# Segment sums of the weighted layers: plain message groups get their own PSUM columns and carry the neighbour count and gate sum in two extra columns

A Trainium2 kernel in raw Bass, reviewed for correctness before it was run.

## The reference

~~~python
import numpy as np
import jax
import jax.numpy as jnp
def _softmax(x, axis=-1):
    return jax.nn.softmax(x, axis=axis)
def _gelu(x):
    return jax.nn.gelu(x, approximate=True)
def _silu(x):
    return jax.nn.silu(x)
def _sigmoid(x):
    return jax.nn.sigmoid(x)
def _layernorm(x, axis=-1, eps=1e-05):
    m = jnp.mean(x, axis=axis, keepdims=True)
    v = jnp.var(x, axis=axis, keepdims=True)
    return (x - m) / jnp.sqrt(v + eps)
def _scatter_add(tgt, idx, src, axis=0):
    return tgt.at[idx].add(src)
def _segment_sum(src, seg, n):
    return jax.ops.segment_sum(src, seg, n)
kernel_name = 'mk_gnn_preln_d4_gnn_r32_a7e525'
def setup_inputs(seed: int=0):
    np.random.seed(seed)
    _w = jnp.asarray
    def _rec_inputs():
        import jax
        import jax.numpy as jnp
        _gk = jax.random.key(seed)
        x = -0.000202 + 1 * jax.random.normal(jax.random.fold_in(_gk, 1), (3125, 64), jnp.float32)
        _s = jax.random.randint(jax.random.fold_in(_gk, 2), (50000,), 0, 3125, jnp.int32)
        _d = jax.random.randint(jax.random.fold_in(_gk, 3), (50000,), 0, 3125, jnp.int32)
        _loop = jnp.arange(3125, dtype=jnp.int32)
        src = jnp.concatenate([_s, _d, _loop])
        dst = jnp.concatenate([_d, _s, _loop])
        _o = jnp.argsort(dst, stable=True)
        src = src[_o]
        dst = dst[_o]
        edge_attr_16 = 0.000196303 + 1.00016 * jax.random.normal(jax.random.fold_in(_gk, 11), (103125, 16), jnp.float32)
        edge_weight1 = jax.random.uniform(jax.random.fold_in(_gk, 13), (103125, 1), jnp.float32, 0.0, 0.999999)
        return (x, src, dst, edge_attr_16, edge_weight1)
    x, src, dst, edge_attr_16, edge_weight1 = _rec_inputs()
    def _L0_gnn_setup():
        import jax, jax.numpy as jnp
        import numpy as np
        N_NODES = 3125
        N_EDGES = 50000
        D_IN = 64
        D_OUT = 64
        def _gcn_block(x, edge_index, edge_w, W, b, gamma, beta):
            n = x.shape[0]
            xw = x @ W
            loop = jnp.arange(n, dtype=edge_index.dtype)
            src = jnp.concatenate([edge_index[0], loop])
            dst = jnp.concatenate([edge_index[1], loop])
            w = jnp.concatenate([edge_w, jnp.ones((n,), dtype=x.dtype)])
            deg = jax.ops.segment_sum(w, dst, num_segments=n)
            dinv = jnp.where(deg > 0, jax.lax.rsqrt(deg), 0.0)
            norm = dinv[src] * w * dinv[dst]
            msg = xw[src] * norm[:, None]
            agg = jax.ops.segment_sum(msg, dst, num_segments=n)
            h = agg + b
            mu = jnp.mean(h, axis=-1, keepdims=True)
            var = jnp.mean(jnp.square(h - mu), axis=-1, keepdims=True)
            hn = (h - mu) * jax.lax.rsqrt(var + 1e-05) * gamma + beta
            return jax.nn.gelu(hn, approximate=False)
        key = jax.random.key(seed)
        ks = jax.random.split(key, 5)
        x = jax.random.normal(ks[0], (N_NODES, D_IN), dtype=jnp.float32)
        edge_index = jax.random.randint(ks[1], (2, N_EDGES), 0, N_NODES, dtype=jnp.int64)
        edge_attr = jax.random.uniform(ks[2], (N_EDGES, 1), dtype=jnp.float32)
        W = jax.random.normal(ks[3], (D_IN, D_OUT), dtype=jnp.float32) * (1.0 / np.sqrt(D_IN))
        b = jnp.zeros((D_OUT,), dtype=jnp.float32)
        gamma = jnp.ones((D_OUT,), dtype=jnp.float32)
        beta = jnp.zeros((D_OUT,), dtype=jnp.float32)
        return {'x': x, 'edge_index': edge_index, 'edge_attr': edge_attr, 'W': W, 'b': b, 'gamma': gamma, 'beta': beta}
    _L0_gnn_all = _L0_gnn_setup()
    _L0_gnn_in = {k: v for k, v in _L0_gnn_all.items() if k in ('W', 'b', 'gamma', 'beta')}
    del _L0_gnn_all
    def _L1_gnn_setup():
        import jax, jax.numpy as jnp
        import numpy as np
        N_NODES = 3125
        N_EDGES = 50000
        IN_DIM = 64
        OUT_DIM = 64
        def _gcn_conv(x, edge_index, W, b):
            n = x.shape[0]
            loop = jnp.arange(n, dtype=edge_index.dtype)
            src = jnp.concatenate([edge_index[0], loop])
            dst = jnp.concatenate([edge_index[1], loop])
            deg = jax.ops.segment_sum(jnp.ones_like(src, dtype=x.dtype), dst, num_segments=n)
            dinv = jax.lax.rsqrt(jnp.maximum(deg, 1.0))
            norm = dinv[src] * dinv[dst]
            h = x @ W
            msg = h[src] * norm[:, None]
            out = jax.ops.segment_sum(msg, dst, num_segments=n)
            return out + b
        key = jax.random.key(seed)
        k1, k2, k3, k4, k5, k6 = jax.random.split(key, 6)
        x = jax.random.normal(k1, (N_NODES, IN_DIM), dtype=jnp.float32)
        edge_index = jax.random.randint(k2, (2, N_EDGES), 0, N_NODES, dtype=jnp.int64)
        s = 1.0 / np.sqrt(IN_DIM)
        W = jax.random.uniform(k3, (IN_DIM, OUT_DIM), minval=-s, maxval=s, dtype=jnp.float32)
        b = jax.random.uniform(k4, (OUT_DIM,), minval=-s, maxval=s, dtype=jnp.float32)
        W_lin = jax.random.uniform(k5, (IN_DIM, OUT_DIM), minval=-s, maxval=s, dtype=jnp.float32)
        b_lin = jax.random.uniform(k6, (OUT_DIM,), minval=-s, maxval=s, dtype=jnp.float32)
        return {'x': x, 'edge_index': edge_index, 'W': W, 'b': b, 'W_lin': W_lin, 'b_lin': b_lin}
    _L1_gnn_all = _L1_gnn_setup()
    _L1_gnn_in = {k: v for k, v in _L1_gnn_all.items() if k in ('W', 'b', 'W_lin', 'b_lin')}
    del _L1_gnn_all
    def _L2_gnn_setup():
        import jax, jax.numpy as jnp
        import numpy as np
        N_NODES = 3125
        N_EDGES = 50000
        D_IN = 64
        D_OUT = 64
        EDGE_DIM = 16
        key = jax.random.key(seed)
        ks = jax.random.split(key, 6)
        x = jax.random.normal(ks[0], (N_NODES, D_IN), dtype=jnp.float32)
        edge_index = jax.random.randint(ks[1], (2, N_EDGES), 0, N_NODES, dtype=jnp.int64)
        edge_feature = jax.random.normal(ks[2], (N_EDGES, EDGE_DIM), dtype=jnp.float32)
        W_edge = jax.random.normal(ks[3], (EDGE_DIM, 1), dtype=jnp.float32) * (1.0 / np.sqrt(EDGE_DIM))
        b_edge = jnp.zeros((1,), dtype=jnp.float32)
        W_node = jax.random.normal(ks[4], (D_OUT, D_IN), dtype=jnp.float32) * (1.0 / np.sqrt(D_IN))
        b_node = jnp.zeros((D_OUT,), dtype=jnp.float32)
        return {'x': x, 'edge_index': edge_index, 'edge_feature': edge_feature, 'W_edge': W_edge, 'b_edge': b_edge, 'W_node': W_node, 'b_node': b_node}
    _L2_gnn_all = _L2_gnn_setup()
    _L2_gnn_in = {k: v for k, v in _L2_gnn_all.items() if k in ('W_edge', 'b_edge', 'W_node', 'b_node')}
    del _L2_gnn_all
    def _L3_gnn_setup():
        import jax, jax.numpy as jnp
        import numpy as np
        N_NODES = 3125
        N_EDGES = 1250000
        D_IN = 64
        D_HID = 64
        D_OUT = 64
        def sage_conv(x, edge_index, w_l, b_l, w_r):
            src, dst = (edge_index[0], edge_index[1])
            n = x.shape[0]
            msg_sum = jax.ops.segment_sum(x[src], dst, num_segments=n)
            deg = jax.ops.segment_sum(jnp.ones((src.shape[0],), x.dtype), dst, num_segments=n)
            mean = msg_sum / jnp.maximum(deg, 1.0)[:, None]
            return mean @ w_l + b_l + x @ w_r
        key = jax.random.key(seed)
        ks = jax.random.split(key, 8)
        x = jax.random.normal(ks[0], (N_NODES, D_IN), dtype=jnp.float32)
        edge_index = jax.random.randint(ks[1], (2, N_EDGES), 0, N_NODES, dtype=jnp.int64)
        s1 = 1.0 / np.sqrt(D_IN)
        s2 = 1.0 / np.sqrt(D_HID)
        w1_l = jax.random.uniform(ks[2], (D_IN, D_HID), jnp.float32, -s1, s1)
        w1_r = jax.random.uniform(ks[3], (D_IN, D_HID), jnp.float32, -s1, s1)
        b1 = jax.random.uniform(ks[4], (D_HID,), jnp.float32, -s1, s1)
        w2_l = jax.random.uniform(ks[5], (D_HID, D_OUT), jnp.float32, -s2, s2)
        w2_r = jax.random.uniform(ks[6], (D_HID, D_OUT), jnp.float32, -s2, s2)
        b2 = jax.random.uniform(ks[7], (D_OUT,), jnp.float32, -s2, s2)
        return {'x': x, 'edge_index': edge_index, 'w1_l': w1_l, 'b1': b1, 'w1_r': w1_r, 'w2_l': w2_l, 'b2': b2, 'w2_r': w2_r}
    _L3_gnn_all = _L3_gnn_setup()
    _L3_gnn_in = {k: v for k, v in _L3_gnn_all.items() if k in ('w1_l', 'b1', 'w1_r', 'w2_l', 'b2', 'w2_r')}
    del _L3_gnn_all
    return {'x': x, 'src': src, 'dst': dst, 'edge_attr_16': edge_attr_16, 'edge_weight1': edge_weight1, 'L0_gnn_W': _L0_gnn_in['W'], 'L0_gnn_b': _L0_gnn_in['b'], 'L0_gnn_gamma': _L0_gnn_in['gamma'], 'L0_gnn_beta': _L0_gnn_in['beta'], 'L1_gnn_W': _L1_gnn_in['W'], 'L1_gnn_b': _L1_gnn_in['b'], 'L1_gnn_W_lin': _L1_gnn_in['W_lin'], 'L1_gnn_b_lin': _L1_gnn_in['b_lin'], 'L2_gnn_W_edge': _L2_gnn_in['W_edge'], 'L2_gnn_b_edge': _L2_gnn_in['b_edge'], 'L2_gnn_W_node': _L2_gnn_in['W_node'], 'L2_gnn_b_node': _L2_gnn_in['b_node'], 'L3_gnn_w1_l': _L3_gnn_in['w1_l'], 'L3_gnn_b1': _L3_gnn_in['b1'], 'L3_gnn_w1_r': _L3_gnn_in['w1_r'], 'L3_gnn_w2_l': _L3_gnn_in['w2_l'], 'L3_gnn_b2': _L3_gnn_in['b2'], 'L3_gnn_w2_r': _L3_gnn_in['w2_r']}
def reference(x, src, dst, edge_attr_16, edge_weight1, L0_gnn_W, L0_gnn_b, L0_gnn_gamma, L0_gnn_beta, L1_gnn_W, L1_gnn_b, L1_gnn_W_lin, L1_gnn_b_lin, L2_gnn_W_edge, L2_gnn_b_edge, L2_gnn_W_node, L2_gnn_b_node, L3_gnn_w1_l, L3_gnn_b1, L3_gnn_w1_r, L3_gnn_w2_l, L3_gnn_b2, L3_gnn_w2_r):
    import jax
    import jax.numpy as jnp
    def _L0_gnn_ref(x, edge_index, edge_attr, W, b, gamma, beta):
        import jax, jax.numpy as jnp
        import numpy as np
        N_NODES = 3125
        N_EDGES = 50000
        D_IN = 64
        D_OUT = 64
        def _gcn_block(x, edge_index, edge_w, W, b, gamma, beta):
            n = x.shape[0]
            xw = x @ W
            loop = jnp.arange(n, dtype=edge_index.dtype)
            src = jnp.concatenate([edge_index[0], loop])
            dst = jnp.concatenate([edge_index[1], loop])
            w = jnp.concatenate([edge_w, jnp.ones((n,), dtype=x.dtype)])
            deg = jax.ops.segment_sum(w, dst, num_segments=n)
            dinv = jnp.where(deg > 0, jax.lax.rsqrt(deg), 0.0)
            norm = dinv[src] * w * dinv[dst]
            msg = xw[src] * norm[:, None]
            agg = jax.ops.segment_sum(msg, dst, num_segments=n)
            h = agg + b
            mu = jnp.mean(h, axis=-1, keepdims=True)
            var = jnp.mean(jnp.square(h - mu), axis=-1, keepdims=True)
            hn = (h - mu) * jax.lax.rsqrt(var + 1e-05) * gamma + beta
            return jax.nn.gelu(hn, approximate=False)
        edge_w = jnp.squeeze(edge_attr, axis=-1)
        return _gcn_block(x, edge_index, edge_w, W, b, gamma, beta)
    def _L1_gnn_ref(x, edge_index, W, b, W_lin, b_lin):
        import jax, jax.numpy as jnp
        import numpy as np
        N_NODES = 3125
        N_EDGES = 50000
        IN_DIM = 64
        OUT_DIM = 64
        def _gcn_conv(x, edge_index, W, b):
            n = x.shape[0]
            loop = jnp.arange(n, dtype=edge_index.dtype)
            src = jnp.concatenate([edge_index[0], loop])
            dst = jnp.concatenate([edge_index[1], loop])
            deg = jax.ops.segment_sum(jnp.ones_like(src, dtype=x.dtype), dst, num_segments=n)
            dinv = jax.lax.rsqrt(jnp.maximum(deg, 1.0))
            norm = dinv[src] * dinv[dst]
            h = x @ W
            msg = h[src] * norm[:, None]
            out = jax.ops.segment_sum(msg, dst, num_segments=n)
            return out + b
        return _gcn_conv(x, edge_index, W, b) + (x @ W_lin + b_lin)
    def _L2_gnn_ref(x, edge_index, edge_feature, W_edge, b_edge, W_node, b_node):
        import jax, jax.numpy as jnp
        import numpy as np
        N_NODES = 3125
        N_EDGES = 50000
        D_IN = 64
        D_OUT = 64
        EDGE_DIM = 16
        gate = jax.nn.sigmoid(edge_feature @ W_edge + b_edge)[:, 0]
        xp = x @ W_node.T + b_node
        row = edge_index[0]
        col = edge_index[1]
        num_nodes = x.shape[0]
        msg = gate[:, None] * xp[col]
        summed = jax.ops.segment_sum(msg, row, num_segments=num_nodes)
        cnt = jax.ops.segment_sum(jnp.ones((row.shape[0],), dtype=xp.dtype), row, num_segments=num_nodes)
        out = summed / jnp.maximum(cnt, 1.0)[:, None]
        return out
    def _L3_gnn_ref(x, edge_index, w1_l, b1, w1_r, w2_l, b2, w2_r):
        import jax, jax.numpy as jnp
        import numpy as np
        N_NODES = 3125
        N_EDGES = 1250000
        D_IN = 64
        D_HID = 64
        D_OUT = 64
        def sage_conv(x, edge_index, w_l, b_l, w_r):
            src, dst = (edge_index[0], edge_index[1])
            n = x.shape[0]
            msg_sum = jax.ops.segment_sum(x[src], dst, num_segments=n)
            deg = jax.ops.segment_sum(jnp.ones((src.shape[0],), x.dtype), dst, num_segments=n)
            mean = msg_sum / jnp.maximum(deg, 1.0)[:, None]
            return mean @ w_l + b_l + x @ w_r
        h = jax.nn.relu(sage_conv(x, edge_index, w1_l, b1, w1_r))
        return sage_conv(h, edge_index, w2_l, b2, w2_r)
    edge_index = jnp.stack([src, dst])
    h = jnp.maximum(_layernorm(x, axis=-1), 0.0)
    x = x + _L0_gnn_ref(h, edge_index, edge_weight1, L0_gnn_W, L0_gnn_b, L0_gnn_gamma, L0_gnn_beta)
    h = jnp.maximum(_layernorm(x, axis=-1), 0.0)
    x = x + _L1_gnn_ref(h, edge_index, L1_gnn_W, L1_gnn_b, L1_gnn_W_lin, L1_gnn_b_lin)
    h = jnp.maximum(_layernorm(x, axis=-1), 0.0)
    x = x + _L2_gnn_ref(h, edge_index, edge_attr_16, L2_gnn_W_edge, L2_gnn_b_edge, L2_gnn_W_node, L2_gnn_b_node)
    h = jnp.maximum(_layernorm(x, axis=-1), 0.0)
    x = x + _L3_gnn_ref(h, edge_index, L3_gnn_w1_l, L3_gnn_b1, L3_gnn_w1_r, L3_gnn_w2_l, L3_gnn_b2, L3_gnn_w2_r)
    return x
_drawn_inputs = setup_inputs
def setup_inputs(seed=0):
    import zlib
    import numpy as np
    out = dict(_drawn_inputs(seed))
    spreads = {'L0_gnn_b': (0.0, 0.1),
     'L0_gnn_gamma': (1.0, 0.2),
     'L0_gnn_beta': (0.0, 0.1),
     'L2_gnn_b_node': (0.0, 0.1)}
    factors = {}
    for name, (base, spread) in spreads.items():
        noise = np.random.default_rng([zlib.crc32(name.encode()), seed]).standard_normal(out[name].shape)
        drawn = base * np.exp(spread * noise) if base else spread * noise
        out[name] = jnp.asarray(drawn.astype(out[name].dtype))
    for name, factor in factors.items():
        out[name] = (out[name] * factor).astype(out[name].dtype)
    return out
~~~

## The kernel before

This version passed the check below.

Parts that the change does not touch are left out, as marked.

~~~python
import concourse.bass as bass
from concourse import mybir
from contextlib import ExitStack
N = 3125
F = 64
E = 103125
EDGE_F = 16
P = 128
T = -(-N // P)
TAIL = N - (T - 1) * P
C = -(-E // P)
E_TAIL = E - (P - 1) * C
B = T * T
HALF = P
ROWS2 = 2 * HALF * B
ROWS = ROWS2 + HALF * T
CH = 2 * B + T
G = 13
GROUPS = C // G
assert GROUPS * G == C and GROUPS % 2 == 0
K = 2 * T + 1
QUADS = -(-K // 4)
KP = 4 * QUADS
MSG_QUADS = [2, 2, 2, 2, 1, 2, 1, 1]
assert sum(MSG_QUADS) == QUADS
NG = len(MSG_QUADS)
FIRST = [4 * sum(MSG_QUADS[:g]) for g in range(NG + 1)]
SPLIT = (1, 3, 5, 7)
PLAIN = [g for g in range(NG) if g not in SPLIT]
TC = T + 1
AHEAD = 2 * NG
RING = 5
assert T % RING == 0 and T % 2 == 1
FAR = 1.0e6
EPS = 1e-5
f32, bf16, f16, i32 = mybir.dt.float32, mybir.dt.bfloat16, mybir.dt.float16, mybir.dt.int32
ALU = mybir.AluOpType
ACT = mybir.ActivationFunctionType
AX = mybir.AxisListType
def gnn(nc, x, src, dst, edge_attr, edge_w, w0, b0, gamma, beta, w1, b1, wlin, blin,
        wedge, bedge, wnode, bnode, w3l, b3, w3r, w4l, b4, w4r, out, slots, count_table, rows_table, added_table,
        marks_table, fields_table):
    ctx = ExitStack()
    with ctx:
        def sb(name, shape, dt=f32):
            return ctx.enter_context(nc.sbuf_tensor(name, shape, dt))
        def sem(name):
            return ctx.enter_context(nc.semaphore(name))
# ... lines 49 to 53 left out
        key = work[:, 5 * C:6 * C + 1]
        sum_f = work[:, 0:2 * 1024].rearrange("p (r e) -> p r e", r=2)
        gat_t = work[:, 2048:2048 + 1024].bitcast(bf16).rearrange("p (r e) -> p r e", r=2)
        split_msg = work[:, 3072:3072 + 1536].bitcast(bf16).rearrange("p (r n c f) -> p r n c f", r=2, n=3, f=F)
# ... lines 58 to 61 left out
        TH = sorting[:, 0:2 * T * 2 * F].bitcast(f32).rearrange("p (t f) -> p t f", t=T)
        scratch = sb("scratch", [P, 2 * B], bf16)
        junk = scratch[:, :].rearrange("p (r b) -> p r b", r=2)
        added_rows = TH[:, :, 0:F]
        added_sums = scratch[:, 0:4 * T].bitcast(f32).rearrange("p (t f) -> p t f", f=2)
        edge_row = sb("edge_row", [1, F + 2])
        edge_dst = sb("edge_dst", [1, 1], i32)
        left_over = sb("left_over", [P, 1])
        left_b = sb("left_b", [P, 1], bf16)
        left_i = sb("left_i", [P, 1], i32)
        before = sb("before", [P, P], bf16)
        after = sb("after", [P, P], bf16)
        ones = sb("ones", [P, P], bf16)
        pos = sb("pos", [P, 4, G])
        place = sb("place", [P, 2, G], i32)
        pay = sb("pay", [P, 2, G, 4])
        slot = sb("slot", [P, CH, 4])
        cnt_out = slot[:, :, :].rearrange("p c f -> p (c f)")[:, 0:TC * P].bitcast(bf16).rearrange(
            "p (r n) -> p r n", r=2)
        msg = [slot[:, :, :].rearrange("p c f -> p (c f)")[:, TC * P + 512 * n:TC * P + 512 * (n + 1)] for n in range(3)]
        assert TC * P + 3 * 512 <= 4 * CH
        near = [sb("near_src", [P, T, KP], bf16), sb("near_dst", [P, T, KP], bf16)]
        far = [sb("far_src", [P, T, KP], bf16), sb("far_dst", [P, T, KP], bf16)]
        wgt = [sb("wgt_src", [P, T, KP]), sb("wgt_dst", [P, T, KP])]
        wparts = sb("wparts", [P, T, KP, 4], bf16)
        iota_f = sb("iota_f", [P, P], f16)
        iota_4 = sb("iota_4", [P, P, 4], bf16)
        iota_p = sb("iota_p", [P, 1])
        ident_h = sb("ident_h", [P, P], bf16)
        ident_f = sb("ident_f", [P, P])
        OH = QUADS * P * 4
        big = sb("big", [P, 2 * OH])
        attr = big[:, 0:C * EDGE_F].rearrange("p (c f) -> p c f", f=EDGE_F)
        oh = big[:, :].bitcast(bf16).rearrange("p (r s q l c) -> p r s q l c", r=2, s=2, q=QUADS, c=4)
        cnt_in = big[:, 0:RING * TC * P // 2].bitcast(bf16).rearrange("p (r n) -> p r n", r=RING)
        X = sb("X", [P, T, F])
        H = TH[:, :, F:2 * F]
        V = sb("V", [P, T, F])
        U = sb("U", [P, T, F])
        msg.append(U[:, :, :].rearrange("p t f -> p (t f)")[:, 0:512])
        marks = U[:, :, :].rearrange("p t f -> p (t f)")[0:1, 0:C].bitcast(i32)
        agg = sb("agg", [P, T, F + 4])
        sq = agg[:, :, 0:F]
        tmp_i = agg[:, :, :].rearrange("p t f -> p (t f)")[:, 0:C].bitcast(i32)
        parts = sb("parts", [P, T, 3, F], bf16)
        stat = sb("stat", [P, 4, T])
        deg = sb("deg", [P, T, 4])
        wsum = sb("wsum", [P, T])
        gsum = sb("gsum", [P, T])
        dinv = sb("dinv", [P, 2, T])
        icnt = sb("icnt", [P, 2, T])
        wedge_b = sb("wedge_b", [P, EDGE_F])
        bedge_b = sb("bedge_b", [P, 1])
        WS = sb("WS", [P, 5, F])
        bias = sb("bias", [P, 7, F])
        wn = sb("wn", [F, F])
        counts = [ctx.enter_context(nc.psum_tensor(f"counts{a}", [P, 2, 512], f32)) for a in range(2)]
        turned_oh = [ctx.enter_context(nc.psum_tensor(f"turned_oh{a}", [P, 1024], bf16)) for a in range(2)]
        acc = [ctx.enter_context(nc.psum_tensor(f"acc{a}", [P, 512], f32)) for a in range(2)]
        tiles = gat = turn = [counts[0][:, 0, :], counts[0][:, 1, :]]
# ... lines 122 to 195 left out
        PRESET = 1
        SRC, DST = 0, 1
        WEIGHTED = {0: DST, 2: SRC}
        COUNTED = (1, 3, 4)
        HALVES = ((0, T // 2), (T // 2, T))
        NQ = -(-T // 4)
        def slot_parts():
            yield (slot[:, 0:2 * B, :].rearrange("p (q b) f -> p q (b f)", q=2),
                   slots[0:ROWS2, :].rearrange("(q p b) f -> p q (b f)", q=2, p=P))
            yield (slot[:, 2 * B:CH, :].rearrange("p b f -> p (b f)"),
                   slots[ROWS2:ROWS, :].rearrange("(p b) f -> p (b f)", p=P))
        def in_pairs(eng, body):
# ... lines 208 to 210 left out
        def flow(eng, *stages):
            def one_tile(o, j, first=False):
                for g in range(NG):
                    for lag, f in stages:
                        tiles_back = -((g - lag) // NG)
                        if not (first and tiles_back):
                            f(o - tiles_back, (j + tiles_back) % 2, (g - lag) % NG)
            one_tile(0, 0, first=True)
            with eng.Fori(0, T // 2) as it:
                one_tile(2 * it + 1, 1)
                one_tile(2 * it + 2, 0)
            for g in range(max(lag for lag, f in stages)):
                for lag, f in stages:
                    if g < lag:
                        f(T - 1, 0, NG + g - lag)
        def tile(ap, o):
            return ap[:, bass.ds(o, 1)]
        block = ctx.enter_context(nc.Block())
        @block.sync
        def _(sp):
# ... lines 231 to 241 left out
            sp.dma_start(X[0:TAIL, T - 1, :], x[(T - 1) * P:N, :]).then_inc(nodes_in, 16)
            for l, (top, bottom) in enumerate(((w0, None), (w1, wlin), (None, None), (w3l, w3r), (w4l, w4r))):
                if top is not None:
                    sp.dma_start(WS[0:F, l, :], top).then_inc(weights_in, 16)
# ... lines 246 to 253 left out
            for here, there in slot_parts():
                sp.dma_start(here, there).then_inc(sorted_in, 16)
            def send(os):
                for o, j in os:
# ... lines 258 to 278 left out
        WEIGHTS = 16 * (7 + 2 + 7)
        @block.gpsimd
        def _(pool):
# ... lines 282 to 288 left out
            pool.iota(iota_4[:, :, :], [[1, P], [0, 4]], base=0, channel_multiplier=0,
                      allow_small_or_imprecise_dtypes=True).then_inc(iotas, 1)
            pool.memset(slot[:, :, 0:2], -1.0).then_inc(iotas, 1)
            pool.memset(slot[:, :, 2:4], 0.0).then_inc(iotas, 1)
            pool.wait_ge(iotas, 7)
            for s, (here, there) in enumerate(slot_parts()):
                pool.dma_start(there, here).then_inc(scattered[s], 16)
            for side in range(2):
                pool.memset(near[side][:, :, :], -1.0)
# ... lines 298 to 318 left out
            def link(ins):
                steps[0] += 1
                ins.then_inc(fix_step, 1)
                pool.wait_ge(fix_step, steps[0])
            def move(to, here, **how):
                moves[0] += 1
                pool.dma_start(to, here, **how).then_inc(fix_moved, 16)
                pool.wait_ge(fix_moved, 16 * moves[0])
            def again(*sems):
# ... lines 328 to 331 left out
            def by_tile(table):
                return table[1:T * P + 1, :].rearrange("(t p) f -> p t f", p=P)
            def add_edges(side, weight, rows):
                link(pool.memset(edge_row[:, :], 1.0))
                link(pool.memset(added_rows, 0.0))
# ... lines 337 to 341 left out
                with pool.Fori(0, P) as p:
# ... lines 343 to 345 left out
                    with pool.Fori(0, C) as c:
                        marked = pool.value_load(marks[0:1, bass.ds(c, 1)], min_val=0, max_val=N)
                        with pool.If(marked > 0):
# ... lines 349 to 354 left out
                            if rows is not None:
                                pool.dma_start(edge_row[0:1, 0:F], rows_table[bass.ds(there, 1), :]).then_inc(edge_in, 16)
                            pool.wait_ge(edge_in, 16 if rows is None else 32)
                            if l in WEIGHTED:
                                pool.tensor_tensor(edge_row[0:1, 0:F], edge_row[0:1, 0:F],
# ... lines 360 to 394 left out
        def _(act):
# ... lines 396 to 416 left out
            act.wait_ge(wn_turned, 1)
            act.copy(WS[0:F, 2, :], acc[1][0:F, 0:F]).then_inc(wn_ready, 1)
            squares()
            root(0)
            def block_part(o, j, g):
# ... lines 422 to 427 left out
                if g == NG - 1:
                    act.copy(tile(deg, o), acc[j][:, 0:4]).then_inc(deg_read, 1)
            act.sem_inc(block_sent, AHEAD)
            flow(act, (0, block_part))
# ... lines 432 to 434 left out
            for l in range(5):
# ... lines 436 to 442 left out
                if l in WEIGHTED:
# ... lines 444 to 459 left out
                    def high(o, j, g):
                        if g in SPLIT:
# ... lines 462 to 465 left out
                            act.copy(split_msg[:, SPLIT.index(g) % 2, 0, 0:w, :].rearrange("p c f -> p (c f)"),
                                     msg[g % 4][:, 0:w * F]).then_inc(high_made, 1)
                    def middle(o, j, g):
                        if g in SPLIT:
                            w = min(K, FIRST[g + 1]) - FIRST[g]
                            act.wait_ge(rest_made, (weighted * T + o) * len(SPLIT) + SPLIT.index(g) + 1)
                            act.copy(split_msg[:, SPLIT.index(g) % 2, 1, 0:w, :].rearrange("p c f -> p (c f)"),
                                     msg[g % 4][:, 0:w * F]).then_inc(middle_made, 1)
                    flow(act, (2, turned_copy), (6, summing_rows), (5, middle), (4, high))
                    weighted += 1
# ... lines 476 to 491 left out
        def _(dve):
            steps_done = [0]
            roots, squares = [0], [0]
            def link(ins):
                steps_done[0] += 1
                ins.then_inc(dve_step, 1)
                dve.wait_ge(dve_step, steps_done[0])
            def rows(ap, width=F):
                return ap.unsqueeze(2).to_broadcast([P, ap.shape[1], width])
            def root():
# ... lines 502 to 504 left out
            def normed(a, summed_up=False):
                if not summed_up:
                    link(dve.tensor_reduce(stat[:, 0, :], a, AX.X, ALU.add))
                link(dve.tensor_scalar(stat[:, 0, :], stat[:, 0, :], -1.0 / F, None, ALU.mult))
                for lo, hi in HALVES:
                    ins = dve.tensor_tensor(V[:, lo:hi, :], a[:, lo:hi, :], rows(stat[:, 0, lo:hi]), ALU.add)
                    ins.then_inc(centred, 1)
                for lo, hi in HALVES:
                    squares[0] += 1
                    dve.wait_ge(squared, squares[0])
                    ins = dve.tensor_reduce(stat[:, 1, lo:hi], sq[:, lo:hi, :], AX.X, ALU.add)
                link(ins)
                dve.tensor_scalar(stat[:, 1, :], stat[:, 1, :], 1.0 / F, EPS, ALU.mult, ALU.add).then_inc(sqrt_in, 1)
# ... lines 518 to 529 left out
            dve.wait_ge(iotas, 3)
            dve.tensor_scalar(ident_h[:, :], iota_f[:, :], iota_p[:, 0:1], None, ALU.is_equal)
            dve.tensor_scalar(ident_f[:, :], iota_f[:, :], iota_p[:, 0:1], None, ALU.is_equal)
            dve.tensor_scalar(before[:, :], iota_f[:, :], iota_p[:, 0:1], None, ALU.is_gt)
            dve.tensor_scalar(after[:, :], iota_f[:, :], iota_p[:, 0:1], None, ALU.is_le).then_inc(consts, 1)
            link(dve.tensor_scalar(rank, tmp_i[:, :], float(E), FAR, ALU.is_ge, ALU.mult))
            dve.wait_ge(edges_in, 96)
            for ids_i, to, field in ((src_i, src_t, 0), (dst_i, dst_t, 1)):
                link(dve.tensor_scalar(tmp_i[:, :], ids_i[:, :], 7, None, ALU.logical_shift_right))
                link(dve.tensor_copy(to, tmp_i[:, :]))
                link(dve.tensor_scalar(tmp_i[:, :], ids_i[:, :], P - 1, None, ALU.bitwise_and))
                link(dve.tensor_copy(payload[:, :, field], tmp_i[:, :]))
            dve.memset(key[:, C:C + 1], FAR)
# ... lines 543 to 548 left out
            link(dve.tensor_tensor(attr, attr, wedge_b[:, :].unsqueeze(1).to_broadcast([P, C, EDGE_F]), ALU.mult))
            dve.tensor_reduce(third, attr, AX.X, ALU.add).then_inc(gate_sum, 1)
            dve.wait_ge(gates, 1)
            link(dve.tensor_tensor(w_in, src_t, dst_t, ALU.not_equal))
            link(dve.scalar_tensor_tensor(out=third, in0=w_in, scalar=FAR, in1=src_t, op0=ALU.mult, op1=ALU.add))
            dve.tensor_scalar(third, third, float(ROWS2 - 2 * P * T), None, ALU.add).then_inc(payloads, 1)
            dve.wait_ge(payloads, 1)
            def place_steps(h, s):
# ... lines 557 to 559 left out
                def step0():
                    dve.wait_ge(rank_read, 2 + G * (group + 1))
                    dve.wait_ge(placed, PRESET + group)
                    dve.tensor_scalar(pos[:, 0, :], rank[:, cols], 3.0 * P, None, ALU.min).then_inc(place_step, 1)
                def step1():
                    dve.wait_ge(place_step, at + 1)
# ... lines 566 to 584 left out
            def mark(col, v):
                dve.tensor_scalar(onehot[:, v % G, :], iota_b[:, :], key[:, bass.ds(col, 1)], None,
                                  ALU.is_equal).then_inc(oh_ready, 1)
            dve.wait_ge(iotas, 4)
# ... lines 589 to 608 left out
            link(dve.scalar_tensor_tensor(out=third, in0=w_in, scalar=float(P), in1=rank, op0=ALU.mult, op1=ALU.add))
            dve.tensor_scalar(third, third, 3.0 * P, None, ALU.is_ge)
            dve.tensor_scalar(dst_i[:, :], dst_i[:, :], 1, None, ALU.add)
            link(dve.tensor_scalar(src_i[:, :], src_i[:, :], 1, None, ALU.add))
            dve.tensor_tensor(src_i[:, :], src_i[:, :], third, ALU.mult)
            link(dve.tensor_reduce(left_over[:, :], third, AX.X, ALU.add))
            dve.tensor_copy(left_b[:, :], left_over[:, :]).then_inc(left_counted, 1)
            dve.wait_ge(left_summed, 1)
            dve.tensor_copy(left_i[:, :], acc[0][:, 0:1]).then_inc(left_known, 1)
            def layer_input(summed_up=False):
                normed(X[:, :, :], summed_up)
                link(dve.scalar_tensor_tensor(out=H[:, :, :], in0=V[:, :, :], scalar=0.0, in1=rows(stat[:, 3, :]),
                                              op0=ALU.max, op1=ALU.mult))
            dve.wait_ge(oh_ready, C + 1)
            dve.wait_ge(nodes_in, 32)
            layer_input()
            dve.wait_ge(sorted_in, 32)
            for q in range(3):
                if q < 2:
                    plane = slot[:, q * B:(q + 1) * B, :]
                    view = [lambda f, plane=plane: plane[:, :, f].rearrange("p (o t) -> p o t", o=T),
                            lambda f, plane=plane: plane[:, :, f].rearrange("p (t o) -> p o t", o=T)]
                    cols = slice(q, 2 * T, 2)
                else:
                    view = [lambda f: slot[:, 2 * B:CH, f].unsqueeze(2)] * 2
                    cols = slice(2 * T, K)
                for side in (DST, SRC):
                    dve.tensor_copy(near[side][:, :, cols], view[side](side))
                    dve.tensor_copy(far[side][:, :, cols], view[side](1 - side))
                    ins = dve.tensor_copy(wgt[side][:, :, cols], view[side](2 if side == DST else 3))
            link(ins)
            dve.memset(wparts[:, :, :, 0], 1.0)
            rest = U[:, :, 0:KP]
            def weight_parts(side):
                return split(wgt[side][:, :, 0:K], lambda n: wparts[:, :, 0:K, n + 1], rest[:, :, 0:K])
            weight_parts(DST).then_inc(wparts_ready, 1)
            def make(side, o, j, g):
                q0, q = FIRST[g] // 4, MSG_QUADS[g]
                for s, ids in enumerate((far[side], near[side])):
                    ins = dve.tensor_tensor(
                        oh[:, j, s, q0:q0 + q, :, :],
                        tile(ids, o)[:, :, 4 * q0:4 * (q0 + q)].rearrange("p a (q c) -> p (a q) c", c=4)
                        .unsqueeze(2).to_broadcast([P, q, P, 4]),
                        iota_4[:, :, :].unsqueeze(1).to_broadcast([P, q, P, 4]), ALU.is_equal)
                ins.then_inc(oh_made, 1)
            dve.wait_ge(iotas, 5)
            def make_counted(o, j, g):
                dve.wait_ge(tiles_full, AHEAD + (o - 2) * NG + g + 1)
                make(DST, o, j, g)
            flow(dve, (0, make_counted))
            dve.wait_ge(deg_read, AHEAD + T)
            dve.wait_ge(tiles_full, AHEAD + NG * T)
            dve.wait_ge(corrected, 1)
            link(dve.tensor_reduce(wsum[:, :], deg[:, :, 1:4], AX.X, ALU.add))
            link(dve.tensor_scalar(dinv[:, 0, :], wsum[:, :], 1.0, None, ALU.add))
            dve.tensor_scalar(stat[:, 1, :], dinv[:, 0, :], 1e-30, None, ALU.max).then_inc(sqrt_in, 1)
            root()
            link(dve.scalar_tensor_tensor(out=dinv[:, 0, :], in0=dinv[:, 0, :], scalar=0.0, in1=stat[:, 3, :],
                                          op0=ALU.is_gt, op1=ALU.mult))
            dve.tensor_scalar(stat[:, 1, :], deg[:, :, 0], 1.0, 1.0, ALU.add, ALU.max).then_inc(sqrt_in, 1)
            root()
            link(dve.tensor_copy(dinv[:, 1, :], stat[:, 3, :]))
            link(dve.tensor_scalar(icnt[:, 0, :], deg[:, :, 0], 1.0, None, ALU.max))
            link(dve.reciprocal(icnt[:, 0, :], icnt[:, 0, :]))
            dve.wait_ge(weights_in, WEIGHTS)
            link(dve.tensor_tensor(bias[:, 1, :], bias[:, 1, :], bias[:, 6, :], ALU.add))
            weighted = counted_layers = 0
            dve.sem_inc(gathered, AHEAD)
            for l in range(5):
# ... lines 678 to 683 left out
                dve.sem_inc(sent_ready, 1)
                for h, (lo, hi) in enumerate(HALVES):
                    dve.wait_ge(nodes_high, 2 * l + h + 1)
                    dve.tensor_tensor(U[:, lo:hi, :], sent[:, lo:hi, :], parts[:, lo:hi, 0, :], ALU.subtract).then_inc(nodes_rest, 1)
                for h, (lo, hi) in enumerate(HALVES):
                    dve.wait_ge(nodes_middle, 2 * l + h + 1)
                    ins = dve.tensor_tensor(parts[:, lo:hi, 2, :], U[:, lo:hi, :], parts[:, lo:hi, 1, :], ALU.subtract)
                ins.then_inc(parts_ready, 1)
                if l in WEIGHTED:
                    side = WEIGHTED[l]
                    def make_rows(o, j, g):
                        dve.wait_ge(summed, AHEAD + (weighted * T + o - 2) * NG + g + 1)
                        make(side, o, j, g)
                    def messages(o, j, g):
                        n = (weighted * T + o) * NG + g
                        w = min(K, FIRST[g + 1]) - FIRST[g]
                        dve.wait_ge(gathered, AHEAD + n + 1)
                        dve.wait_ge(summed, AHEAD + n - 3)
                        dve.tensor_tensor(msg[g % 4][:, 0:w * F].rearrange("p (c f) -> p c f", f=F),
                                          gat[g % 2][:, 0:w * F].rearrange("p (c f) -> p c f", f=F),
                                          tile(wgt[side], o)[:, :, FIRST[g]:FIRST[g] + w].rearrange("p a k -> p (a k)")
                                          .unsqueeze(2).to_broadcast([P, w, F]), ALU.mult).then_inc(msg_ready, 1)
                    def rest_of(o, j, g):
                        if g in SPLIT:
                            w = min(K, FIRST[g + 1]) - FIRST[g]
                            here = msg[g % 4][:, 0:w * F]
                            dve.wait_ge(high_made, (weighted * T + o) * len(SPLIT) + SPLIT.index(g) + 1)
                            dve.tensor_tensor(here, here, split_msg[:, SPLIT.index(g) % 2, 0, 0:w, :]
                                              .rearrange("p c f -> p (c f)"), ALU.subtract).then_inc(rest_made, 1)
                    def low(o, j, g):
                        if g in SPLIT:
                            w = min(K, FIRST[g + 1]) - FIRST[g]
                            high, middle, low = [split_msg[:, SPLIT.index(g) % 2, n, 0:w, :].rearrange("p c f -> p (c f)")
                                                 for n in range(3)]
                            dve.wait_ge(middle_made, (weighted * T + o) * len(SPLIT) + SPLIT.index(g) + 1)
                            dve.tensor_tensor(low, msg[g % 4][:, 0:w * F], middle, ALU.subtract).then_inc(split_ready, 1)
                    def take(o, j, g):
                        if g == NG - 1:
                            dve.wait_ge(summed, AHEAD + (weighted * T + o + 1) * NG)
                            if l == 2:
                                dve.tensor_copy(tile(agg, o)[:, :, F:F + 4].rearrange("p a f -> p (a f)"),
                                                acc[j][:, 3 * F:3 * F + 4])
                            dve.tensor_reduce(tile(agg, o)[:, :, 0:F].rearrange("p a f -> p (a f)"),
                                              acc[j][:, 0:3 * F].rearrange("p (x f) -> p f x", x=3),
                                              AX.X, ALU.add).then_inc(agg_ready, 1)
                    flow(dve, (0, make_rows), (5, rest_of), (4, messages), (6, low), (8, take))
                    weighted += 1
                    dve.wait_ge(agg_ready, AHEAD + weighted * T)
                else:
                    if l == 1:
                        weight_parts(SRC).then_inc(wparts_ready, 1)
                    with dve.Fori(0, T // RING) as it:
                        for r in range(RING):
                            m = counted_layers * T + RING * it + r
                            dve.wait_ge(counted, AHEAD + m + 1)
                            dve.tensor_reduce(tile(agg, RING * it + r)[:, :, 0:F].rearrange("p a f -> p (a f)"),
                                              acc[r % 2][:, 0:3 * F].rearrange("p (x f) -> p f x", x=3),
                                              AX.X, ALU.add).then_inc(counts_read, 1)
                    counted_layers += 1
                    dve.wait_ge(counts_read, AHEAD + counted_layers * T)
                dve.wait_ge(corrected, l + 2)
                if l == 2:
                    link(dve.tensor_reduce(gsum[:, :], agg[:, :, F + 1:F + 4], AX.X, ALU.add))
                    link(dve.tensor_scalar(icnt[:, 1, :], agg[:, :, F], 1.0, None, ALU.max))
                    link(dve.reciprocal(icnt[:, 1, :], icnt[:, 1, :]))
                    link(dve.tensor_tensor(TH[:, :, F], gsum[:, :], icnt[:, 1, :], ALU.mult))
                for q in range(NQ):
                    a, b = 4 * q, min(T, 4 * q + 4)
                    if l < 2:
                        link(dve.tensor_tensor(U[:, a:b, :], agg[:, a:b, 0:F], V[:, a:b, :], ALU.add))
                        sums, scale = U[:, a:b, :], dinv[:, l, a:b]
                    else:
                        sums, scale = agg[:, a:b, 0:F], icnt[:, 1 if l == 2 else 0, a:b]
                    dve.tensor_tensor(TH[:, a:b, 0:F], sums, rows(scale), ALU.mult).then_inc(th_ready, 1)
                for q in range(NQ):
                    n = NQ * l + q
                    a, b = 4 * q, min(T, 4 * q + 4)
                    dve.wait_ge(projected, n + 1)
                    came = proj[n % 2][:, 0:(b - a) * F].rearrange("p (t f) -> p t f", f=F)
                    if l == 2:
                        dve.tensor_tensor(X[:, a:b, :], X[:, a:b, :], came, ALU.add).then_inc(proj_read, 1)
                    else:
                        dve.tensor_tensor(U[:, a:b, :], came,
                                          bias[:, {0: 0, 1: 1, 3: 2, 4: 3}[l], :].unsqueeze(1).to_broadcast([P, b - a, F]),
                                          ALU.add).then_inc(proj_read, 1)
                    dve.wait_ge(proj_read, n + 1)
                    if l == 0:
                        ins = dve.tensor_reduce(stat[:, 0, a:b], U[:, a:b, :], AX.X, ALU.add)
                    elif l == 3:
                        ins = dve.tensor_scalar(H[:, a:b, :], U[:, a:b, :], 0.0, None, ALU.max)
                    elif l == 4:
                        dve.tensor_tensor(X[:, a:b, :], X[:, a:b, :], U[:, a:b, :], ALU.add).then_inc(result, 1)
                    else:
                        if l == 1:
                            link(dve.tensor_tensor(X[:, a:b, :], X[:, a:b, :], U[:, a:b, :], ALU.add))
                        ins = dve.tensor_reduce(stat[:, 0, a:b], X[:, a:b, :], AX.X, ALU.add)
                if l < 4:
                    link(ins)
# ... lines 782 to 790 left out
        def _(pe):
# ... lines 792 to 817 left out
            pe.wait_ge(left_counted, 1)
            pe.matmul(acc[0][:, 0:1], ones[:, :], left_b[:, :], start=True, stop=True).then_inc(left_summed, 1)
            pe.wait_ge(weights_in, WEIGHTS)
            pe.transpose(acc[1][0:F, 0:F], wn[:, :], ident_f[0:F, 0:F]).then_inc(wn_turned, 1)
            pe.wait_ge(wn_ready, 1)
            pe.wait_ge(wparts_ready, 1)
            def count_tiles(o, j, g):
# ... lines 825 to 827 left out
                if g == 0:
                    pe.wait_ge(deg_read, AHEAD + o - 1)
                for k in range(FIRST[g], min(K, FIRST[g + 1])):
                    t = k // 2 - FIRST[g] // 2
                    rows_n = oh[:, j, 1, k // 4, :, k % 4]
                    pe.matmul(tiles[g % 2][:, t * P:(t + 1) * P], oh[:, j, 0, k // 4, :, k % 4], rows_n,
                              start=(k % 2 == 0), stop=(k % 2 == 1 or k == K - 1))
                    ins = pe.matmul(acc[j][:, 0:4], rows_n, tile(wparts, o)[:, :, k, :].rearrange("p a w -> p (a w)"),
                                    start=(k == 0), stop=(k == K - 1))
                ins.then_inc(tiles_full, 1)
            flow(pe, (0, count_tiles))
            weighted = counted_layers = 0
            for l in range(5):
                pe.wait_ge(parts_ready, l + 1)
                if l in WEIGHTED:
                    side = WEIGHTED[l]
                    pe.wait_ge(wparts_ready, weighted + 1)
                    def turn_oh(o, j, g):
                        n = (weighted * T + o) * NG + g
                        pe.wait_ge(oh_made, T * NG + n + 1)
                        pe.wait_ge(gat_ready, AHEAD + n - 1)
                        for k in range(FIRST[g], min(K, FIRST[g + 1])):
                            c = k - FIRST[g]
                            ins = pe.transpose(turned_oh[g % 2][:, c * P:(c + 1) * P], oh[:, j, 0, k // 4, :, k % 4], ident_h[:, :])
                        ins.then_inc(oh_turned, 1)
                    def gather(o, j, g):
                        n = (weighted * T + o) * NG + g
                        pe.wait_ge(gat_ready, AHEAD + n + 1)
                        pe.wait_ge(msg_ready, AHEAD + n - 1)
                        for k in range(FIRST[g], min(K, FIRST[g + 1])):
                            c = k - FIRST[g]
                            for part in range(3):
                                here = parts[:, k // 2, part, :] if k < 2 * T else tile(parts, o)[:, :, part, :].rearrange("p a f -> p (a f)")
                                ins = pe.matmul(gat[g % 2][:, c * F:(c + 1) * F], gat_t[:, g % 2, c * P:(c + 1) * P], here,
                                                start=(part == 0), stop=(part == 2))
                        ins.then_inc(gathered, 1)
                    def sum_up(o, j, g):
                        n = (weighted * T + o) * NG + g
                        if g in SPLIT:
                            pe.wait_ge(split_ready, (weighted * T + o) * len(SPLIT) + SPLIT.index(g) + 1)
                        else:
                            pe.wait_ge(msg_ready, AHEAD + n + 1)
                            pe.wait_ge(sum_ready, (weighted * T + o) * len(PLAIN) + PLAIN.index(g) + 1)
                        if g == 0:
                            pe.wait_ge(agg_ready, AHEAD + weighted * T + o - 1)
                        for k in range(FIRST[g], min(K, FIRST[g + 1])):
                            c = k - FIRST[g]
                            if g in SPLIT:
                                ins = pe.matmul(acc[j][:, 0:3 * F], oh[:, j, 1, k // 4, :, k % 4],
                                                split_msg[:, SPLIT.index(g) % 2, :, c, :],
                                                start=False, stop=(k == K - 1), skip_group_check=True)
                            else:
                                ins = pe.matmul(acc[j][:, 0:F], sum_f[:, PLAIN.index(g) % 2, c * P:(c + 1) * P],
                                                msg[g % 4][:, c * F:(c + 1) * F],
                                                start=(k == 0), stop=False, skip_group_check=True)
                            if l == 2:
                                ins = pe.matmul(acc[j][:, 3 * F:3 * F + 4], oh[:, j, 1, k // 4, :, k % 4],
                                                tile(wparts, o)[:, :, k, :].rearrange("p a w -> p (a w)"),
                                                start=False, stop=(k == K - 1), skip_group_check=True)
                        ins.then_inc(summed, 1)
                    flow(pe, (2, turn_oh), (3, gather), (7, sum_up))
                    weighted += 1
                else:
                    with pe.Fori(0, T // RING) as it:
                        for r in range(RING):
                            o = RING * it + r
                            m = counted_layers * T + o
                            pe.wait_ge(counts_in[r], 16 * (counted_layers * (T // RING) + it + 1))
                            pe.wait_ge(counts_read, AHEAD + (m - 1 if r else m))
                            for t in range(TC):
                                here = (parts[:, t, :, :] if t < T else tile(parts, o).rearrange("p a x f -> p (a x) f"))
                                ins = pe.matmul(acc[r % 2][:, 0:3 * F], cnt_in[:, r, t * P:(t + 1) * P],
                                                here.rearrange("p x f -> p (x f)"), start=(t == 0), stop=(t == TC - 1))
                            ins.then_inc(counted, 1)
                    counted_layers += 1
# ... lines 903 to 922 left out
_INS = ["x", "src", "dst", "edge_attr_16", "edge_weight1", "L0_gnn_W", "L0_gnn_b", "L0_gnn_gamma", "L0_gnn_beta",
        "L1_gnn_W", "L1_gnn_b", "L1_gnn_W_lin", "L1_gnn_b_lin", "L2_gnn_W_edge", "L2_gnn_b_edge", "L2_gnn_W_node",
        "L2_gnn_b_node", "L3_gnn_w1_l", "L3_gnn_b1", "L3_gnn_w1_r", "L3_gnn_w2_l", "L3_gnn_b2", "L3_gnn_w2_r"]
def kernel(**inputs):
# ... lines 927 to 931 left out
    for name in _INS:
        a = _np.ascontiguousarray(inputs[name])
        arrays[f"in_{name}"] = a
        args.append(nc.dram_tensor(f"in_{name}", a.shape, mybir.dt.from_np(a.dtype), kind="ExternalInput").ap())
    args.append(nc.dram_tensor("out", (N, F), f32, kind="ExternalOutput").ap())
    args.append(nc.dram_tensor("slots", (ROWS, 4), f32).ap())
    args.append(nc.dram_tensor("count_table", (T, P, TC * P), bf16).ap())
    args.append(nc.dram_tensor("rows_table", (T * P + 1, F), f32).ap())
    args.append(nc.dram_tensor("added_table", (T * P + 1, F + 2), f32).ap())
    args.append(nc.dram_tensor("marks_table", (2, P, C), i32).ap())
    args.append(nc.dram_tensor("fields_table", (P * C, 4), f32).ap())
# ... lines 943 to 945 left out
~~~

## The change

In the weighted layers, the fp32 ("plain") message groups now sum into their own 64 PSUM columns instead of sharing those of the split groups. Each plain message row is widened to 66 floats, holding the message, a constant one and the edge weight. In layer 2 the same fp32 matmul then delivers the neighbour count and the gate sum, so the separate four-column `wparts` matmul remains only for the split groups. `take` folds four blocks of 64 columns, and the layer-2 epilogue adds the plain and split counts and gate sums.

~~~diff
--- before.py
+++ after.py
@@ -26,8 +26,9 @@
 NG = len(MSG_QUADS)
 FIRST = [4 * sum(MSG_QUADS[:g]) for g in range(NG + 1)]
 SPLIT = (1, 3, 5, 7)
 PLAIN = [g for g in range(NG) if g not in SPLIT]
+assert all(g % 4 in (0, 2) for g in PLAIN)
 TC = T + 1
 AHEAD = 2 * NG
 RING = 5
 assert T % RING == 0 and T % 2 == 1
@@ -77,10 +78,12 @@
         pay = sb("pay", [P, 2, G, 4])
         slot = sb("slot", [P, CH, 4])
         cnt_out = slot[:, :, :].rearrange("p c f -> p (c f)")[:, 0:TC * P].bitcast(bf16).rearrange(
             "p (r n) -> p r n", r=2)
-        msg = [slot[:, :, :].rearrange("p c f -> p (c f)")[:, TC * P + 512 * n:TC * P + 512 * (n + 1)] for n in range(3)]
-        assert TC * P + 3 * 512 <= 4 * CH
+        PW = F + 2
+        msg = [slot[:, :, :].rearrange("p c f -> p (c f)")[:, TC * P + 8 * PW * n:TC * P + 8 * PW * (n + 1)] for n in range(3)]
+        plain_msg = {n: msg[n].rearrange("p (c f) -> p c f", f=PW) for n in (0, 2)}
+        assert TC * P + 3 * 8 * PW <= 4 * CH
         near = [sb("near_src", [P, T, KP], bf16), sb("near_dst", [P, T, KP], bf16)]
         far = [sb("far_src", [P, T, KP], bf16), sb("far_dst", [P, T, KP], bf16)]
         wgt = [sb("wgt_src", [P, T, KP]), sb("wgt_dst", [P, T, KP])]
         wparts = sb("wparts", [P, T, KP, 4], bf16)
@@ -99,9 +102,9 @@
         V = sb("V", [P, T, F])
         U = sb("U", [P, T, F])
         msg.append(U[:, :, :].rearrange("p t f -> p (t f)")[:, 0:512])
         marks = U[:, :, :].rearrange("p t f -> p (t f)")[0:1, 0:C].bitcast(i32)
-        agg = sb("agg", [P, T, F + 4])
+        agg = sb("agg", [P, T, F + 6])
         sq = agg[:, :, 0:F]
         tmp_i = agg[:, :, :].rearrange("p t f -> p (t f)")[:, 0:C].bitcast(i32)
         parts = sb("parts", [P, T, 3, F], bf16)
         stat = sb("stat", [P, 4, T])
@@ -637,8 +640,10 @@
                     dve.tensor_copy(far[side][:, :, cols], view[side](1 - side))
                     ins = dve.tensor_copy(wgt[side][:, :, cols], view[side](2 if side == DST else 3))
             link(ins)
             dve.memset(wparts[:, :, :, 0], 1.0)
+            for n in plain_msg:
+                dve.memset(plain_msg[n][:, :, F], 1.0)
             rest = U[:, :, 0:KP]
             def weight_parts(side):
                 return split(wgt[side][:, :, 0:K], lambda n: wparts[:, :, 0:K, n + 1], rest[:, :, 0:K])
             weight_parts(DST).then_inc(wparts_ready, 1)
@@ -698,9 +703,16 @@
                         n = (weighted * T + o) * NG + g
                         w = min(K, FIRST[g + 1]) - FIRST[g]
                         dve.wait_ge(gathered, AHEAD + n + 1)
                         dve.wait_ge(summed, AHEAD + n - 3)
-                        dve.tensor_tensor(msg[g % 4][:, 0:w * F].rearrange("p (c f) -> p c f", f=F),
+                        if g in SPLIT:
+                            here = msg[g % 4][:, 0:w * F].rearrange("p (c f) -> p c f", f=F)
+                        else:
+                            here = plain_msg[g % 4][:, 0:w, 0:F]
+                            if l == 2:
+                                dve.tensor_copy(plain_msg[g % 4][:, 0:w, F + 1],
+                                                tile(wgt[side], o)[:, :, FIRST[g]:FIRST[g] + w].rearrange("p a k -> p (a k)"))
+                        dve.tensor_tensor(here,
                                           gat[g % 2][:, 0:w * F].rearrange("p (c f) -> p c f", f=F),
                                           tile(wgt[side], o)[:, :, FIRST[g]:FIRST[g] + w].rearrange("p a k -> p (a k)")
                                           .unsqueeze(2).to_broadcast([P, w, F]), ALU.mult).then_inc(msg_ready, 1)
                     def rest_of(o, j, g):
@@ -720,12 +732,12 @@
                     def take(o, j, g):
                         if g == NG - 1:
                             dve.wait_ge(summed, AHEAD + (weighted * T + o + 1) * NG)
                             if l == 2:
-                                dve.tensor_copy(tile(agg, o)[:, :, F:F + 4].rearrange("p a f -> p (a f)"),
-                                                acc[j][:, 3 * F:3 * F + 4])
+                                dve.tensor_copy(tile(agg, o)[:, :, F:F + 6].rearrange("p a f -> p (a f)"),
+                                                acc[j][:, 4 * F:4 * F + 6])
                             dve.tensor_reduce(tile(agg, o)[:, :, 0:F].rearrange("p a f -> p (a f)"),
-                                              acc[j][:, 0:3 * F].rearrange("p (x f) -> p f x", x=3),
+                                              acc[j][:, 0:4 * F].rearrange("p (x f) -> p f x", x=4),
                                               AX.X, ALU.add).then_inc(agg_ready, 1)
                     flow(dve, (0, make_rows), (5, rest_of), (4, messages), (6, low), (8, take))
                     weighted += 1
                     dve.wait_ge(agg_ready, AHEAD + weighted * T)
@@ -742,10 +754,12 @@
                     counted_layers += 1
                     dve.wait_ge(counts_read, AHEAD + counted_layers * T)
                 dve.wait_ge(corrected, l + 2)
                 if l == 2:
-                    link(dve.tensor_reduce(gsum[:, :], agg[:, :, F + 1:F + 4], AX.X, ALU.add))
-                    link(dve.tensor_scalar(icnt[:, 1, :], agg[:, :, F], 1.0, None, ALU.max))
+                    link(dve.tensor_reduce(gsum[:, :], agg[:, :, F + 3:F + 6], AX.X, ALU.add))
+                    dve.tensor_tensor(gsum[:, :], gsum[:, :], agg[:, :, F + 1], ALU.add)
+                    link(dve.tensor_tensor(icnt[:, 1, :], agg[:, :, F], agg[:, :, F + 2], ALU.add))
+                    link(dve.tensor_scalar(icnt[:, 1, :], icnt[:, 1, :], 1.0, None, ALU.max))
                     link(dve.reciprocal(icnt[:, 1, :], icnt[:, 1, :]))
                     link(dve.tensor_tensor(TH[:, :, F], gsum[:, :], icnt[:, 1, :], ALU.mult))
                 for q in range(NQ):
                     a, b = 4 * q, min(T, 4 * q + 4)
@@ -876,13 +890,15 @@
                                 ins = pe.matmul(acc[j][:, 0:3 * F], oh[:, j, 1, k // 4, :, k % 4],
                                                 split_msg[:, SPLIT.index(g) % 2, :, c, :],
                                                 start=False, stop=(k == K - 1), skip_group_check=True)
                             else:
-                                ins = pe.matmul(acc[j][:, 0:F], sum_f[:, PLAIN.index(g) % 2, c * P:(c + 1) * P],
-                                                msg[g % 4][:, c * F:(c + 1) * F],
+                                width = F if l == 0 else PW
+                                ins = pe.matmul(acc[j][:, 3 * F:3 * F + width],
+                                                sum_f[:, PLAIN.index(g) % 2, c * P:(c + 1) * P],
+                                                plain_msg[g % 4][:, c, 0:width],
                                                 start=(k == 0), stop=False, skip_group_check=True)
-                            if l == 2:
-                                ins = pe.matmul(acc[j][:, 3 * F:3 * F + 4], oh[:, j, 1, k // 4, :, k % 4],
+                            if l == 2 and g in SPLIT:
+                                ins = pe.matmul(acc[j][:, 3 * F + PW:3 * F + PW + 4], oh[:, j, 1, k // 4, :, k % 4],
                                                 tile(wparts, o)[:, :, k, :].rearrange("p a w -> p (a w)"),
                                                 start=False, stop=(k == K - 1), skip_group_check=True)
                         ins.then_inc(summed, 1)
                     flow(pe, (2, turn_oh), (3, gather), (7, sum_up))
~~~

## The check

The check is the build for the chip, then a run in the instruction-level simulator with its race detector on. The run must end, and the outputs must be finite and agree with the reference within bounds. The ways it can end:

A. it passes
B. a data race: two accesses to the same memory (SBUF, PSUM or DRAM) that nothing orders, a PSUM bank conflict among them
C. a semaphore race: a wait that different increments can meet, or an increment or clear that is not ordered with a wait and can change what the wait sees
D. deadlock or hang: instructions wait on each other for ever, whether the build finds the cycle, the simulator stops, or the run times out
E. NaN or inf turns up in an output or on the way
F. wrong values: finite, but they differ from the reference by more than the check allows
G. a read of memory that was never written or still holds another tile's data, or an access out of bounds
H. the build refuses the kernel: no space, an operand or instruction that the hardware rules do not allow, or a check of the builder such as low-precision accumulation
I. the chip stops the program with an error

## The review, before the run

Constants: T=25, K=51, NG=8, FIRST=[0,8,16,24,32,36,44,48,52]. The plain groups 0, 2, 4, 6 have w=8, 8, 4, 4; the split groups 1, 3, 5, 7 have w=8, 8, 8, 3.

**PSUM written-bits (most exposed).** `acc[j]` is one bank. The only `start=True` of a tile is now at columns 192.., on k=0. The split matmuls into 0:192 and the layer-2 matmuls into 258:262 use `start=False`, so they rely on that start clearing the whole bank.
- The Trainium skill's PSUM page gives the zero region as the whole 2 KiB bank containing the output, so columns below the start are cleared too.
- The old version already needed this: its start covered 0:64, while 64:192 held set bits from the previous tile.
- `flow` with lag 7 runs `sum_up(o, 0)` before groups 1..7 of tile o, and group 0 is plain, so the clear comes first.
- Columns 192:258 now get a start and never a stop. Every matmul here has `skip_group_check=True`, and stop does not change the sums.

**Column map.** The plain output covers 192:258, with the count at 256 and the weight sum at 257. The split `wparts` matmul covers 258:262. `take` copies 256:262 into `agg[:, :, F:F+6]`, giving F = plain count, F+1 = plain gate sum, F+2 = split count and F+3..F+5 = split gate parts. The epilogue adds F with F+2, and F+1 with the reduction of F+3:F+6. A correction added at F and F+1, the old count and first part, would still enter both totals. In layer 0, 0:256 is fully written before the x=4 reduction, and 256 onward is neither written nor read.

**Message buffers.** The plain groups use g%4 = 0, 2, 0, 2 and the split groups use 1, 3, 1, 3, so the 66-float pitch never mixes with the 64-float one. The end is 3328 + 3·528 = 4912 ≤ 5100. `cnt_out` stops at 3328, so it cannot overwrite the ones column.

**Ones column.** DVE sets it after `link(ins)`, once the copies out of `slot` are finished. `sorted_in` already covers the load DMAs into `slot`. Later `messages` writes touch only 0:F and F+1. PE sees the ones through the much later `msg_ready` from the same engine.

**Weight column.** The `tensor_copy` into F+1 follows the same two waits as the product. `summed, AHEAD + n - 3` means group n-4, the previous user of that buffer, has been summed. The product's `msg_ready` follows the copy in DVE order. The two writes hit disjoint columns; interleaved strided DVE writes with no wait between them already occur in the `near`/`far` copies. Rows 0:w are written and only c<w is read. Layer 0 uses `width = F`, so it never reads F+1.

**Values.** An empty slot has index -1 and an all-zero one-hot row, so a constant one does not count it. `wgt[side]` is `wgt[SRC]` in layer 2, the data from which `wparts` was rebuilt in layer 1. The fp32 matmul carries the weights without splitting.

**Semaphores.** `summed`, `msg_ready` and `agg_ready` still get one increment per trip. `ins` is the last matmul in every branch, including a plain group in layer 2. `acc[j]` reuse still waits on `agg_ready`. Dropping the plain groups' reads of `oh` only relaxes an order that `make_rows` still enforces through `summed`.

**Epilogue.** The first `gsum` reduction is linked. The in-place add is not linked itself, but the next linked DVE instruction follows it, and more links come before `TH[:, :, F]` reads it.

**Space.** `agg` grows by 200 bytes per partition. The visible tensors come to roughly 184 KB; some allocations are not shown. `tmp_i` needs 806 of 1750 words.

Least trust: the never-stopped group at 192:258, then the hidden space margin.

Chances: A 90, B 2, C 0.5, D 0.5, E 0.5, F 3, G 1, H 2, I 0.5.

Forecast: A

## The result

The version passed the check.

## Which parts matter

Each of these was run through the same check:

- the change without its part at lines 30 to 30 (from `TC = T + 1`) of the kernel before: passed the check
- the change without its part at lines 103 to 641 (from `agg = sb("agg", [P, T, F + 4])`) of the kernel before: was refused by the build ("IndexError: slice (Some(64), Some(70), None) for dimension 2 is out of range [0, 68] for [128, 1, 68] /   line 739, in _: flow(dve, (0, make_rows), (5, rest_of), (4, messages), (6, low), (8, take)) /   line 223, in flow: one_tile(2 * it + 1, 1)")

## Why

**The bank clear.** All of a tile's sums share the bank `acc[j]`. The only matmul of a tile that starts a group is the plain one with `start=(k == 0)`, which now writes from column 3·64 = 192. The split matmuls into 0:192, and in layer 2 the `wparts` matmul into 258:262, use `start=False`. They stay right because a start clears the written bits of the whole bank, not only of its own columns. The Trainium skill's "PSUM — Partial Sum Buffer" page says this. Their first write in a tile therefore overwrites the sums of the tile that used the bank before.

The old code leaned on the same rule, since its start covered 0:64 and 64:192 had none. Group 0 is plain, and `flow(pe, (2, turn_oh), (3, gather), (7, sum_up))` runs `sum_up` for group 0 at the last step of a tile and groups 1 to 7 in the next seven steps, so the clear comes first. Putting 0 into `SPLIT` would leave no start at all, and sums would run on from tile to tile (not run). Reuse of the bank is still held back by `pe.wait_ge(agg_ready, AHEAD + weighted * T + o - 1)`.

**The columns.** Plain sums occupy 192:256, the plain count 256 and the plain gate sum 257. The split `wparts` columns start at `3 * F + PW` = 258. `take` copies `4 * F:4 * F + 6` into six columns of `agg`. The epilogue joins F with F+2, and F+1 with the reduction of F+3:F+6, so each column is used exactly once. Starting the gate reduction at F+2 would add the split count to the gate sum (not run). In layer 0 `width` is F, and the four blocks of 64 that `take` reduces are all written.

**The message rows.** Plain groups use buffers 0 and 2, split groups 1 and 3, so the two pitches never meet in one buffer. The buffers end at 3328 + 3·528 = 4912 of 5100 words, and `cnt_out` stops at 3328.

The ones are set after `link(ins)`, when the copies out of `slot` are done. Before those copies, word 3328 + 64 = 3392 is field 0 of slot column 848, a source index. A memset between the load of `slot` and those copies would have destroyed it (not run). Later writes touch only 0:F and F+1, so the ones last through both weighted layers.

**The weight column.** The `tensor_copy` into F+1 stands after `dve.wait_ge(summed, AHEAD + n - 3)`, so group n-4, the last user of that buffer, has been summed. It precedes the product that carries `msg_ready` on the same engine, and PE waits for that value. Moved above the wait, it would overwrite weights PE may still be reading (not run).

**The epilogue.** The in-place add to `gsum` carries no link. The reduction before it is linked, and three linked instructions stand between it and the product that reads `gsum`.

**What the runs decide.** The full change passes, and it also passes without `assert all(g % 4 in (0, 2) for g in PLAIN)`, so that line is only a guard. Without the part spanning lines 103 to 641, the build refuses the kernel: `take` slices 64:70 of an `agg` only 68 wide. That shows the wider `agg` is needed. The part's range reaches to the memset of the ones, and the build stopped first, so the memset was not tested alone.

No run isolates the bank clear, the column map or the waits. The lines that add left-over edges to `agg` are not printed. That they still land where the epilogue expects is inferred from the pass, as far as the input leaves such edges, which is not shown.

## On a chip

The sums in 0:192 and 258:262 need a start at column 192 to clear the bank's bits on a real core. The Trainium skill's "PSUM — Partial Sum Buffer" page reports that as measured on trn2. Whether the change is faster, or its fp32 gate sums differ in the last bits on a chip, rests on nothing shown.

## The review in hindsight

The forecast was right. The step that decided it was "columns below the start are cleared too", joined to the check that `sum_up(o, 0)` comes before groups 1 to 7. Without both, moving the only start to column 192 would look like a fault. The column map, the buffer ends and the `summed` wait were each closed with numbers, and `agg` was matched to six columns. The run without that part shows that the old width of 68 is too small.

One weak spot is the space line. "The visible tensors come to roughly 184 KB" is given without its sum. The declarations of `work` and `sorting` are not printed, so a total near that figure has to include sizes implied by their views. The review did mark the margin as hidden and kept a small chance for H. For left-over edges it argued conditionally ("would still enter both totals"), which is as far as the printed lines go.

## What to carry to other kernels

When a change moves the one matmul that starts a group to other columns of a shared PSUM bank, check that a start still comes first in that bank on every trip. On trn2 the clear covers the whole bank on the quadrants written, so columns outside the start's output can rely on it in those quadrants, and a second start in the bank while their sums are open would clear their bits too; check for that as well. When an accumulator gains columns, follow the new width through the matmul output, the copy out, the destination tensor and the epilogue; a destination left at its old width was refused here by the build.
